# A change to a kernel

A Trainium2 kernel in raw Bass. Each change is traced through the code before it is run; then its result is given, and at the end why.

## The inputs

From the reference program:

~~~python
kernel_name = 'mk_vit_tower_d2_tok_img256_r4_c4d653'
~~~

The reference program's inputs, by name, type and shape:

~~~text
x: float32 [128, 1, 64, 64]
L0_tok_W: float32 [7, 64]
L0_tok_b: float32 [64]
L0_attn_Wk: float32 [64, 64]
L0_attn_bk: float32 [64]
L0_attn_Wq: float32 [64, 64]
L0_attn_bq: float32 [64]
L0_attn_Wv: float32 [64, 64]
L0_attn_bv: float32 [64]
L0_attn_Wr: float32 [64, 64]
L0_attn_br: float32 [64]
L0_ffn_gate_w: float32 [64, 16]
L0_ffn_gate_b: float32 [16]
L0_ffn_w1: float32 [16, 64, 128]
L0_ffn_w2: float32 [16, 64, 128]
L0_ffn_w3: float32 [16, 128, 64]
L1_attn_wqv_w: float32 [1536, 64]
L1_attn_wqv_b: float32 [1536]
L1_attn_wk: float32 [8, 64]
L1_attn_fanin_w: float32 [64, 64]
L1_attn_fanin_b: float32 [64]
L1_ffn_route_id: int32 [64]
L1_ffn_Wi: float32 [128, 64]
L1_ffn_bi: float32 [128]
L1_ffn_Wr: float32 [2, 16, 128, 128]
L1_ffn_br: float32 [2, 16, 128]
L1_ffn_Ws: float32 [2, 1, 128, 128]
L1_ffn_bs: float32 [2, 1, 128]
L1_ffn_Wo: float32 [64, 128]
L1_ffn_bo: float32 [64]
~~~

## The kernel

This version passes the check below. Parts that the changes do not touch are left out, as marked.

~~~python
from contextlib import ExitStack
import numpy as np
import concourse.bass as bass
from concourse import mybir
F32 = mybir.dt.float32
F16 = mybir.dt.float16
I32 = mybir.dt.int32
ALU = mybir.AluOpType
ACT = mybir.ActivationFunctionType
AX = mybir.AxisListType
P = 128
IMGS = 128
S = 64
D = 64
PAIRS = IMGS // 2
HEADS = 8
EXPERTS = 16
HID = 128
EPS = 1e-5
# ... lines 20 to 26 stand in the diff
LO_SCALE = 2048.0
KA = 96
QK = HEADS * D
def haar_rows(n):
    lo, hi = np.zeros((n // 2, n)), np.zeros((n // 2, n))
    for k in range(n // 2):
        lo[k, 2 * k] = lo[k, 2 * k + 1] = hi[k, 2 * k] = np.sqrt(0.5)
        hi[k, 2 * k + 1] = -np.sqrt(0.5)
    return lo, hi
def resize_rows(n, to=8):
    scale = n / to
    centre = (np.arange(to) + 0.5) * scale - 0.5
    w = np.maximum(0.0, 1.0 - np.abs(centre[:, None] - np.arange(n)[None, :]) / scale)
    return w / w.sum(1, keepdims=True)
def wavelet_operators():
    l1, h1 = haar_rows(64)
    l2, h2 = haar_rows(32)
    return np.stack([resize_rows(16) @ l2 @ l1, resize_rows(16) @ h2 @ l1, resize_rows(32) @ l1, resize_rows(32) @ h1])
MAPS = [(0, 0), (1, 0), (0, 1), (1, 1), (3, 2), (2, 3), (3, 3)]
def constants():
    ops = wavelet_operators()
    rows = np.zeros((2, 64, 4, 2, 8))
    for b in range(2):
        rows[b, :, :, b, :] = ops.transpose(2, 0, 1)
    cols = np.zeros((7, 2, 8, 2, 64))
    for m, (row, col) in enumerate(MAPS):
# ... lines 53 to 68 left out
    return {
# ... lines 70 to 72 left out
        "c_row": row_of.reshape(P, 2 * HEADS).astype(np.float32),
# ... lines 74 to 77 left out
def build(nc, a, out, scratch):
    with ExitStack() as ctx:
# ... lines 80 to 102 left out
        absd0 = sb("absd0", [P, NA * 1024])
# ... lines 104 to 110 left out
        absd1 = sb("absd1", [P, NA * 1024])
# ... lines 112 to 131 left out
        wk_diag = sb("wk_diag", [KA, HEADS, D])
# ... lines 133 to 135 left out
        row_of = sb("row_of", [P, 2 * HEADS])
        esum = sb("esum", [P, 2 * P])
        xs1 = sb("xs1", [P, 2 * D])
        xT1 = sb("xT1", [KA, 2, P])
# ... lines 140 to 147 left out
        attn = sb("attn", [P, S + 1, HEADS])
        zst = sb("zst", [P, 2, HEADS])
        expd = sb("expd", [P, HEADS, S + 1])
        attk = sb("attk", [P, HEADS, S])
        attq = sb("attq", [P, 4, P])
        vf = sb("vf", [P, 2, 2, 4, D])
        vb = sb("vb", [P, 2, HEADS, D])
# ... lines 155 to 187 left out
        abse = [t[:, NP * 1024:NA * 1024].rearrange("p (m n) -> p m n", m=4) for t in (absd0, absd1)]
# ... lines 189 to 201 left out
        X = {n: sem("d_" + n) for n in (
            "xs", "wk_in", "consts", "xT_ps", "xT_sb", "xTq", "q_ps", "k_ps", "qlo_ps", "klo_ps", "half", "tb0", "tb1",
            "diffD", "diffA", "red", "abs", "tree", "pooled", "e_ps", "esum", "et_ps", "etaken", "spread0", "spread1", "exp", "zr", "attk", "attq_ps", "attq",
            "o_ps", "tanh", "y", "yT_ps", "yT", "fan_ps", "hx", "sum", "vb_ps", "vb", "vf_ps", "vf")}
        mlp_in = sem("mlp_in")
        wc_ready = sem("wc_ready")
        M = {n: sem("e_" + n) for n in (
            "xT_ps", "xT", "h0_ps", "h0", "selp", "seld", "h1_ps", "h1", "h2_ps", "h2", "o_ps", "hb", "fin", "out")}
        block = ctx.enter_context(nc.Block())
        def layernorm_dve(dve, k):
# ... lines 212 to 217 left out
            dve.tensor_scalar(mean, total, 1.0 / D, None, ALU.mult).then_inc(step, 1)
            dve.wait_ge(step, 2)
            dve.tensor_tensor(x, h[:], mean.unsqueeze(2).to_broadcast([P, PAIRS, D]), ALU.subtract).then_inc(step, 1)
            dve.wait_ge(step, 3)
            dve.tensor_tensor(sq, x, x, ALU.mult).then_inc(step, 1)
# ... lines 223 to 225 left out
            dve.tensor_scalar(var, total, 1.0 / D, EPS, ALU.mult, ALU.add).then_inc(step, 1)
# ... lines 227 to 229 left out
            dve.tensor_tensor(t, r, r, ALU.mult).then_inc(step, 1)
            dve.wait_ge(step, 8)
            dve.tensor_tensor(t, t, var, ALU.mult).then_inc(step, 1)
            dve.wait_ge(step, 9)
            dve.tensor_scalar(t, t, -0.5, 1.5, ALU.mult, ALU.add).then_inc(step, 1)
            dve.wait_ge(step, 10)
            dve.tensor_tensor(r, r, t, ALU.mult).then_inc(step, 1)
            dve.wait_ge(step, 11)
            dve.tensor_tensor(x, x, r.unsqueeze(2).to_broadcast([P, PAIRS, D]), ALU.mult).then_inc(xn_ready[k], 1)
# ... lines 239 to 241 left out
        def layernorm_part(dve, c):
# ... lines 243 to 251 left out
            dve.tensor_scalar(mean, total, 1.0 / D, None, ALU.mult).then_inc(step, 1)
            dve.wait_ge(step, n + 2)
            dve.tensor_tensor(x, h[:, at, :], mean.unsqueeze(2).to_broadcast(wide), ALU.subtract).then_inc(step, 1)
            yield
            dve.wait_ge(step, n + 3)
            dve.tensor_tensor(squares, x, x, ALU.mult).then_inc(step, 1)
# ... lines 258 to 260 left out
            dve.tensor_scalar(var, total, 1.0 / D, EPS, ALU.mult, ALU.add).then_inc(step, 1)
# ... lines 262 to 265 left out
            dve.tensor_tensor(t, r, r, ALU.mult).then_inc(step, 1)
            dve.wait_ge(step, n + 8)
            dve.tensor_tensor(t, t, var, ALU.mult).then_inc(step, 1)
            dve.wait_ge(step, n + 9)
            dve.tensor_scalar(t, t, -0.5, 1.5, ALU.mult, ALU.add).then_inc(step, 1)
            dve.wait_ge(step, n + 10)
            dve.tensor_tensor(r, r, t, ALU.mult).then_inc(step, 1)
            yield
            dve.wait_ge(step, n + 11)
            dve.tensor_tensor(x, x, r.unsqueeze(2).to_broadcast(wide), ALU.mult).then_inc(xn_ready[3], 1)
            yield
        def select_weights(eng, g, js, done):
            if g >= 3:
                eng.wait_ge(M["h2"], 4 * (g - 2))
            for j in js:
                r = eng.value_load(route[0:1, 4 * g + j:4 * g + j + 1], min_val=0, max_val=EXPERTS - 1)
                op = eng.tensor_copy(wsel[g % 3][:, :, j, :].unsqueeze(2), wc[:, :, bass.ds(r, 1), :])
# ... lines 283 to 292 left out
        def _(sp):
# ... lines 294 to 298 left out
            for b in range(2):
# ... lines 300 to 304 left out
                sp.dma_start(bk2[at, :], a["L0_attn_bk"].unsqueeze(1)).then_inc(attn_in, 16)
                sp.dma_start(br2[at, :], a["L0_attn_br"].unsqueeze(1)).then_inc(attn_in, 16)
# ... lines 307 to 321 left out
            sp.dma_start(gate[D:D + 1, :], a["L0_ffn_gate_b"].unsqueeze(0)).then_inc(moe_in, 16)
# ... lines 323 to 326 left out
            sp.dma_start(wqv[D:D + 1, :], a["L1_attn_wqv_b"].unsqueeze(0)).then_inc(l1_in, 16)
            sp.dma_start(fan[0:D, :], a["fanin_t"]).then_inc(l1_in, 16)
            sp.dma_start(fan[D:D + 1, :], a["L1_attn_fanin_b"].unsqueeze(0)).then_inc(l1_in, 16)
            sp.dma_start(route[:], a["L1_ffn_route_id"].unsqueeze(0)).then_inc(l1_in, 16)
            sp.dma_start(wi[0:D, :], a["wi_t"]).then_inc(mlp_in, 16)
            sp.dma_start(wi[D:D + 1, :], a["L1_ffn_bi"].unsqueeze(0)).then_inc(mlp_in, 16)
            sp.wait_ge(w12_ready, 2)
            sp.dma_start(wc, a["wrb_t"]).then_inc(mlp_in, 16)
            sp.dma_start(ws[:], a["wsb_t"]).then_inc(mlp_in, 16)
            sp.dma_start(wo[:], a["wo_t"]).then_inc(mlp_in, 16)
            sp.dma_start(bo[:], a["L1_ffn_bo"].partition_broadcast(P)).then_inc(mlp_in, 16)
            def spread_gates(g, b, first):
                sp.wait_ge(C["gT"], g + 1)
                for k in range(8):
                    if not (first and k < 4):
                        sp.wait_ge(C["yw"], 8 * g + k - 3)
                    sp.dma_start(gB[0:64, k % 4, :],
                                 gT[2 * k:P:EXPERTS, b, :].unsqueeze(1).to_broadcast([8, 8, 512])).then_inc(C[f"gb{k % 4}"], 16)
            for b in range(2):
                spread_gates(b, b, b == 0)
            with sp.Fori(1, G4 // 2) as i:
                for b in range(2):
                    spread_gates(2 * i + b, b, False)
            sp.wait_ge(C["sum"], G4)
            sp.wait_ge(xn_ready[2], 1)
# ... lines 352 to 358 stand in the diff
                            sp.wait_ge(X["half"], 4 * p + 2 * kind + part + 1)
                        for half in range(2):
                            src = qk[64 * b + 32 * half:64 * b + 32 * half + 32, kind, part, :]
                            to = slice(64 * kind + 32 * part, 64 * kind + 32 * part + 32)
                            dst = blocks[to, b, :, half, :] if kind == 0 else blocks[to, b, half, :, :]
                            sp.dma_start(dst, src.unsqueeze(1).to_broadcast([32, 2, QK])).then_inc(X[f"tb{b}"], 16)
            def spread(p, odd, b, j, first):
                if j == 0:
                    sp.wait_ge(X["red"], ND * (2 * p + b) + 8)
                else:
                    sp.wait_ge(X["red"], ND * (2 * p + b + 1))
                    sp.wait_ge(X["pooled"], 2 * p + b + 1)
                    sp.wait_ge(X["etaken"], p + 1)
                if not first:
                    sp.wait_ge(X["exp"], p)
                sp.dma_start(attn[64 * b + 32 * j:64 * b + 32 * j + 32, 0:S, :].rearrange("p s h -> p (s h)"),
                             score[:, odd, b, P * j:P * j + P]).then_inc(X[f"spread{b}"], 16)
            def load_pair(at):
                sp.dma_start(xs1[:, 0:D].unsqueeze(1), xn[:, at, :]).then_inc(X["xs"], 16)
            def pair(q, odd, at, following):
                fill_blocks(q, 1, at == 0)
                if at >= 1:
                    for j in range(2):
                        for b in range(2):
                            spread(q - 1, 1 - odd, b, j, at == 1)
# ... lines 384 to 404 left out
        def _(pe):
# ... lines 406 to 575 left out
            def turn(p, at):
                if at >= 3:
                    pe.wait_ge(X["sum"], p - 3)
                if at == 2:
                    pe.wait_ge(X["etaken"], p - 2)
                pe.wait_ge(X["xs"], 16 * (p + 1))
                pe.transpose(ps[7][:, 0:P], xs1[:], ident[:]).then_inc(X["xT_ps"], 1)
# ... lines 583 to 590 left out
            def low(p, odd, kind):
                pe.wait_ge(X["half"], 4 * p + 2 * kind + 1)
                pe.matmul(ps[6], neg_eye[:], qk[:, kind, 0, :], start=False, stop=True, skip_group_check=True).then_inc(X["klo_ps" if kind else "qlo_ps"], 1)
            def values_b(p, odd, at):
                pe.wait_ge(X["half"], 4 * (p + 2))
                if at >= 3:
                    pe.wait_ge(X["attq"], p - 1)
                pe.matmul(ps[6], xT1[:, odd, :], wqv[:, 2 * QK:3 * QK], start=True, stop=True).then_inc(X["vb_ps"], 1)
            def values_f(p, odd):
                pe.wait_ge(X["vb"], p + 1)
                for image in range(2):
                    for half in range(2):
                        w = wqv[:, QK:2 * QK].rearrange("k (n o d) -> k n o d", o=2, d=D)[:, :, half, :]
                        mm = pe.matmul(ps[6][64 * half:64 * half + 64, 256 * image:256 * image + 256],
                                       xT1[:, odd, 64 * image:64 * image + 64], w, start=True, stop=True)
                mm.then_inc(X["vf_ps"], 1)
            def turn_attn(p):
                pe.wait_ge(X["attk"], p + 1)
                pe.wait_ge(X["half"], 4 * (p + 4))
                for n in range(4):
                    mm = pe.transpose(ps[6][:, P * n:P * n + P], attk[:, 2 * n:2 * n + 2, :].rearrange("p h s -> p (h s)"), ident[:])
                mm.then_inc(X["attq_ps"], 1)
            def attend(p, odd, part):
                if part == 0:
# ... lines 615 to 617 left out
                attend_part(p, odd, part)
            def attend_part(p, odd, part):
                if part == 0:
# ... lines 621 to 625 left out
                for n in range(4 * part - 4, 4 * part):
                    for image in range(2):
                        at = slice(64 * image, 64 * image + 64)
                        mm = pe.matmul(ps[7][at, P:P + D], attk[at, n, :], vb[at, odd, n, :], start=False, stop=(n == HEADS - 1))
                if part == 2:
                    mm.then_inc(X["o_ps"], 1)
            def turn_y(p):
                pe.wait_ge(X["y"], p + 1)
                pe.transpose(ps[7][:, 256:256 + P], osb[:, 1, :, :].rearrange("p a d -> p (a d)"), ident[:]).then_inc(X["yT_ps"], 1)
            def fan_in(p):
                pe.wait_ge(X["yT"], p + 1)
                pe.matmul(ps[7][:, 192:256], yT[:], fan[:], start=True, stop=True).then_inc(X["fan_ps"], 1)
            def sum_e(p, first, ahead=True):
                if ahead:
                    pe.wait_ge(X["xTq"], 2 * p + 6)
                pe.wait_ge(X["abs"], 4 * NA * (p + 1))
# ... lines 642 to 648 left out
            def turn_e(p):
                pe.wait_ge(X["esum"], p + 1)
                for g in range(2):
                    mm = pe.matmul(ps[7][:, 256 + 16 * g:272 + 16 * g], esum[:, P * g:P * g + P], row_of[:], start=True, stop=True)
                mm.then_inc(X["et_ps"], 1)
            def image(q, b, at, extra):
# ... lines 655 to 657 left out
                for k, path in enumerate(ORDERS[b]):
                    if path == "D":
                        if not (at == 0 and b == 0 and d < 2):
                            pe.wait_ge(X["red"], ND * s + d - 1)
                        unit, bank, done = 2 * d, 2 * (d % 2), "diffD"
                        d += 1
                    else:
                        for n in range(2):
                            if not (at == 0 and b == 0 and u == 0):
                                pe.wait_ge(X["abs"], 2 * NA * s + 2 * u + n - 1)
                            if path == "A":
                                unit = 2 * (ND + u) + n
                                mm = pe.matmul(ps[4 + n], pick[:, unit % 8, :], blocks[:, b, unit // 16, unit // 8 % 2, :],
                                               start=True, stop=True)
                            else:
                                for m in range(2):
                                    mm = pe.matmul(ps[4 + n][:, 256 * m:256 * m + 256],
                                                   blocks[:, b, 1, 1, P * (2 * n + m):P * (2 * n + m) + P],
                                                   pick[:, 6:8, :].rearrange("p a b -> p (a b)"), start=True, stop=True)
                            mm.then_inc(X["diffA"], 1)
                        u += 1
                        extra(b, k)
                        continue
                    for n in range(2):
                        mm = pe.matmul(ps[bank + n], pick[:, unit % 8 + n, :], blocks[:, b, unit // 16, unit // 8 % 2, :],
                                       start=True, stop=True)
                    mm.then_inc(X[done], 1)
                    extra(b, k)
# ... lines 686 to 711 stand in the diff
                                turn_attn(q - 2)
                            if k == 10:
                                attend(q - 2, odd, 0)
# ... lines 715 to 722 stand in the diff
            queries(0, 0)
            low(0, 0, 0)
            keys(0, 0)
            low(0, 0, 1)
            for q in range(4):
                pair(q, q % 2, q)
            with pe.Fori(2, PAIRS // 2) as i:
                for odd in range(2):
# ... lines 731 to 737 stand in the diff
            sum_e(last, False, False)
            turn_e(last)
            pe.wait_ge(X["etaken"], PAIRS)
            def last_turn(p):
                pe.wait_ge(X["attk"], p + 1)
                pe.wait_ge(X["vf"], PAIRS)
                for n in range(4):
                    mm = pe.transpose(ps[6][:, P * n:P * n + P], attk[:, 2 * n:2 * n + 2, :].rearrange("p h s -> p (h s)"), ident[:])
                mm.then_inc(X["attq_ps"], 1)
            def last_attend(p, odd):
                pe.wait_ge(X["sum"], p)
                pe.wait_ge(X["attq"], p + 1)
                for part in range(3):
                    attend_part(p, odd, part)
            def mlp_turn(g):
                pe.wait_ge(xn_ready[3], g // PARTS + 1)
                if g:
                    pe.wait_ge(M["xT"], g)
                for j in range(4):
                    m = 1 if j else 2
                    mm = pe.transpose(ps[0][0:D * m, P * j:P * j + P],
                                      xn[:, 4 * g + j:4 * g + j + m, :].rearrange("p n d -> p (n d)"), ident[:])
                mm.then_inc(M["xT_ps"], 1)
            def mlp_first(g):
                pe.wait_ge(M["xT"], g + 1)
# ... lines 763 to 775 left out
            def mlp_out(g):
# ... lines 777 to 781 left out
                mm.then_inc(M["o_ps"], 1)
            last_turn(last - 1)
            last_attend(last - 1, 0)
            turn_y(last - 1)
            fan_in(last - 1)
            last_turn(last)
            pe.wait_ge(mlp_in, MLP_IN)
            for i in range(G4 + 4):
# ... lines 790 to 801 left out
                if i == 1:
                    turn_y(last)
                if i == 2:
                    fan_in(last)
        @block.scalar
        def _(act):
# ... lines 808 to 820 left out
            nc.scalar.activation(w12_hi[:].rearrange("p w e n -> p (w e n)"), big2[:, 0:PAIRS * D], ACT.Copy, scale=W_SCALE).then_inc(w12_ready, 1)
# ... lines 822 to 870 left out
            def spread_gates(g, b, k, first):
                if not (first and k < 4):
                    act.wait_ge(C["yw"], 8 * g + k - 3)
                act.dma_start(gB[64:P, k % 4, :],
                              gT[2 * k + 1:P:EXPERTS, b, :].unsqueeze(1).to_broadcast([8, 8, 512])).then_inc(C[f"gb{k % 4}"], 16)
            def moe_group(g, b, first):
# ... lines 877 to 879 left out
                for k in range(8):
                    n = 8 * g + k
                    for e in range(2):
# ... lines 883 to 885 left out
                        nc.scalar.activation(silu[:, e, :], ps[e], ACT.Silu, scale=1.0 / W_SCALE).then_inc(C["silu"], 1)
# ... lines 887 to 890 left out
                    if k == 5:
                        act.wait_ge(C["gap"], g + 2)
                        nc.scalar.activation(gst[:, 5, :], gst[:, 4, :], ACT.Tanh, scale=0.5).then_inc(C["tanh"], 1)
# ... lines 894 to 897 left out
            nc.scalar.activation(gst[:, 5, :], gst[:, 4, :], ACT.Tanh, scale=0.5).then_inc(C["tanh"], 1)
# ... lines 899 to 905 left out
            def prepare_x(p, odd):
                act.wait_ge(X["xT_ps"], p + 1)
                nc.scalar.copy(xT1[0:D, odd, :], ps[7][0:D, 0:P]).then_inc(X["xT_sb"], 1)
                for image in range(2):
                    at = slice(64 * image, 64 * image + 64)
                    nc.scalar.copy(xTq[0:D, at].rearrange("d (i x t) -> d x i t", i=2, x=4),
                                   ps[7][0:D, at].rearrange("d (x i t) -> d x i t", x=4, i=2)).then_inc(X["xTq"], 1)
            def high_q(p, first):
                act.wait_ge(X["q_ps"], p + 1)
                if not first:
                    act.wait_ge(X["tb0"], FILL * p)
                    act.wait_ge(X["tb1"], FILL * p)
                nc.scalar.activation(qk[:, 0, 0, :], ps[6], ACT.Copy, scale=1.0 / LO_SCALE).then_inc(X["half"], 1)
            def high_k(p):
                act.wait_ge(X["k_ps"], p + 1)
                nc.scalar.activation(qk[:, 1, 0, :], ps[6], ACT.Copy, scale=1.0 / LO_SCALE).then_inc(X["half"], 1)
            def low(p, kind):
                act.wait_ge(X["klo_ps" if kind else "qlo_ps"], p + 1)
                nc.scalar.copy(qk[:, kind, 1, :], ps[6]).then_inc(X["half"], 1)
            def values_b(p, odd, first):
                act.wait_ge(X["vb_ps"], p + 1)
                if not first:
                    act.wait_ge(X["o_ps"], p - 1)
                nc.scalar.copy(vb[:, odd].rearrange("p h d -> p (h d)"), ps[6]).then_inc(X["vb"], 1)
            def values_f(p, odd):
                act.wait_ge(X["vf_ps"], p + 1)
                nc.scalar.copy(vf[:, odd].rearrange("p i n d -> p (i n d)"), ps[6]).then_inc(X["vf"], 1)
            def absolute(s, odd, u, q, first):
                for n in range(2):
                    act.wait_ge(X["diffA"], 2 * NA * s + 2 * u + n + 1)
                    if u == 0 and n == 0 and not first:
                        act.wait_ge(X["pooled"], s - 1)
                    if u == NP and n == 0 and not first:
                        act.wait_ge(X["e_ps"], q)
                    if u < NP:
                        nc.scalar.activation(absd[odd][:, 16 * u + 8 * n:16 * u + 8 * n + 8, :],
                                             ps[4 + n].rearrange("p (h w) -> p h w", w=D), ACT.Abs).then_inc(X["abs"], 1)
                    else:
                        nc.scalar.activation(abse[odd][:, 2 * n:2 * n + 2, :].rearrange("p m n -> p (m n)"), ps[4 + n],
                                             ACT.Abs).then_inc(X["abs"], 1)
            def copy_e(p):
                act.wait_ge(X["e_ps"], p + 1)
                act.wait_ge(X["et_ps"], p)
                nc.scalar.copy(esum[:], ps[7][:, 0:2 * P]).then_inc(X["esum"], 1)
            def take_e(p, odd, at):
                act.wait_ge(X["et_ps"], p + 1)
                if at >= 2:
                    for b in range(2):
                        act.wait_ge(X[f"spread{b}"], SPREAD * (p - 1))
                nc.scalar.copy(score[:, odd, :, 240:256].rearrange("p b (g h) -> p g b h", g=2),
                               ps[7][:, 256:288].rearrange("p (g b h) -> p g b h", g=2, b=2)).then_inc(X["etaken"], 1)
            def exponentials(p, part, first):
                if part == 0:
                    act.wait_ge(X["spread0"], SPREAD * (p + 1))
                    act.wait_ge(X["spread1"], SPREAD * (p + 1))
                    if not first:
                        act.wait_ge(X["attk"], p)
                        act.wait_ge(X["zr"], p)
                for n in range(2 * part, 2 * part + 2):
                    op = nc.scalar.activation(expd[:, n, :], attn[:, :, n], ACT.Exp, scale=-(float(D) ** -0.5),
# ... lines 966 to 971 stand in the diff
            def gate_o(p):
                act.wait_ge(X["o_ps"], p + 1)
                nc.scalar.activation(osb[:, 0, 0, :], ps[7][:, P:P + D], ACT.Tanh, scale=0.851).then_inc(X["tanh"], 1)
            def turned_y(p):
                act.wait_ge(X["yT_ps"], p + 1)
# ... lines 977 to 1018 stand in the diff
            high_q(0, True)
            low(0, 0)
            high_k(0)
            low(0, 1)
            for q in range(4):
                pair(q, q % 2, q)
            with act.Fori(2, PAIRS // 2) as i:
                for odd in range(2):
# ... lines 1027 to 1033 stand in the diff
            def root(c):
                act.wait_ge(ln_step[3], 11 * c + 6)
                at = slice(PAIRS // PARTS * c, PAIRS // PARTS * (c + 1))
                nc.scalar.activation(stat[:, 3, at], stat[:, 2, at], ACT.Sqrt).then_inc(ln_sd[3], 1)
            def mlp_turned(g):
                act.wait_ge(M["xT_ps"], g + 1)
                nc.scalar.copy(xT5[0:D, g % 2, :], ps[0][0:D, :]).then_inc(M["xT"], 1)
            def mlp_first(g):
                act.wait_ge(M["h0_ps"], g + 1)
                nc.scalar.activation(hm[:, 0, g % 2, :], ps[1], ACT.Relu).then_inc(M["h0"], 1)
            def mlp_layer(g, l):
                act.wait_ge(M[f"h{l + 1}_ps"], g + 1)
                if l and g >= 2:
                    act.wait_ge(M["o_ps"], g - 1)
# ... lines 1048 to 1058 stand in the diff
                if i % 4 == 2 and i // 4 + 1 < PARTS:
                    root(i // 4 + 1)
                if i < G4:
                    mlp_turned(i)
                if 1 <= i < G4 + 1:
                    mlp_first(i - 1)
                if 2 <= i < G4 + 2:
                    mlp_layer(i - 2, 0)
                if i >= 3:
                    mlp_layer(i - 3, 1)
                if i == 0:
                    gate_o(last)
                if i == 1:
                    turned_y(last)
        @block.vector
        def _(dve):
            dve.memset(kT[:], 0.0)
            dve.memset(attn[:, S, :], 0.0).then_inc(pads, 1)
            dve.memset(osb[:], 0.0).then_inc(pads, 1)
            dve.memset(xs1[:], 0.0).then_inc(pads, 1)
            dve.memset(pair_ones[:], 0.0).then_inc(pads, 1)
            dve.memset(xn[:, PAIRS:, :], 0.0).then_inc(pads, 1)
            for t in (xT4[D:KA, :], xT1[D:KA], xTq[D:KA, :], yT[D:KA, :], gate[D:KA, :], wqv[D:KA, :], fan[D:KA, :], wi[D:KA, :], xT5[D:KA]):
                dve.memset(t, 0.0).then_inc(pads, 1)
            dve.wait_ge(pads, 14)
            for t in (xT4[D:D + 1, :], xT1[D:D + 1], xTq[D:D + 1, :], yT[D:D + 1, :], xT5[D:D + 1]):
# ... lines 1085 to 1093 left out
            for u in range(8):
                dve.wait_ge(tok_ps, u + 1)
                dve.tensor_tensor(tok_rows[:, u, :].rearrange("p (c d) -> p c d", d=D),
                                  ps[4 + u % 2].rearrange("p (c d) -> p c d", d=D),
                                  tok_b[:].unsqueeze(1).to_broadcast([P, 8, D]), ALU.add).then_inc(tok_sb, 1)
# ... lines 1099 to 1102 left out
            dve.scalar_tensor_tensor(out=w12_lo[:].rearrange("p w e n -> p (w e n)"), in0=big2[:, 0:PAIRS * D], scalar=W_SCALE,
                                     in1=w12_hi[:].rearrange("p w e n -> p (w e n)"), op0=ALU.mult,
# ... lines 1105 to 1110 left out
            def linear_kmax(g):
# ... lines 1112 to 1115 left out
                dve.tensor_tensor(kexp[g % 2], kexp[g % 2], kmax.unsqueeze(2).to_broadcast([P, 8, D]),
                                  ALU.subtract).then_inc(B["kcen"], 1)
            def linear_qv(g):
# ... lines 1119 to 1121 left out
                for u in range(2):
                    dve.wait_ge(B["qv_ps"], 2 * g + u + 1)
                    dve.tensor_tensor(qv[g % 2][:, 2 * u:2 * u + 2, :, :].rearrange("p u a m -> p u (a m)"),
                                      ps[1 + u].rearrange("p (u n) -> p u n", u=2),
                                      bqv[:].rearrange("p a b d -> p (a b d)").unsqueeze(1).to_broadcast([P, 2, 256]),
# ... lines 1127 to 1143 left out
            for g in range(G8):
# ... lines 1145 to 1149 left out
                for j in range(8):
                    if j % 4 == 0:
                        dve.wait_ge(B["ctx_ps"], 2 * g + j // 4 + 1)
                    op = dve.scalar_tensor_tensor(out=ctx_bd[:, j, :], in0=ps[5 + j // 4][:, P * (j % 4):P * (j % 4) + P],
                                                  scalar=kst[:, g % 2, 2, j:j + 1], in1=same_head[:], op0=ALU.mult, op1=ALU.mult)
# ... lines 1155 to 1171 left out
            def gating(g, b):
# ... lines 1173 to 1175 left out
                ranks = rank[:].unsqueeze(1).to_broadcast(spread)
# ... lines 1177 to 1181 left out
                def wide(v):
                    return v.unsqueeze(2).to_broadcast(spread)
# ... lines 1184 to 1188 left out
                after(dve.tensor_tensor(t, t, ranks, ALU.mult))
# ... lines 1190 to 1193 left out
                after(dve.scalar_tensor_tensor(out=two, in0=one, scalar=-1e30, in1=logit[:], op0=ALU.mult, op1=ALU.add))
# ... lines 1195 to 1198 left out
                after(dve.tensor_tensor(t, t, ranks, ALU.mult))
# ... lines 1200 to 1206 left out
                after(dve.tensor_tensor(t, t, wide(th), ALU.mult))
# ... lines 1208 to 1212 left out
                dve.tensor_scalar(disp[:, b], one.unsqueeze(2).to_broadcast([P, 4, 8, EXPERTS]), 0.5, None, ALU.mult).then_inc(C["disp"], 1)
                assert n[0] == GATE
                yield
            def weigh(g, b, k, at):
# ... lines 1217 to 1226 left out
                dve.tensor_tensor(out, ps[4 + k % 2], gB[:, k % 4, :], ALU.mult).then_inc(C["yw"], 1)
# ... lines 1228 to 1231 left out
            def moe_group(g, b, last, at):
                gates = None
                for k in range(8):
                    n = 8 * g + k
                    for e in range(2):
# ... lines 1237 to 1240 left out
                        dve.scalar_tensor_tensor(out=hid[:, 2 * (k % 2) + e, :], in0=ps[2 + e], scalar=1.0 / W_SCALE,
                                                 in1=silu[:, e, :], op0=ALU.mult, op1=ALU.mult).then_inc(C["hid"], 1)
# ... lines 1243 to 1269 left out
            dve.tensor_scalar(neg_eye[:], ident[:], -LO_SCALE, None, ALU.mult).then_inc(X["consts"], 1)
            dve.wait_ge(l1_in, L1_IN)
            dve.tensor_scalar(wqv[:, 0:QK], wqv[:, 0:QK], LO_SCALE, None, ALU.mult).then_inc(X["consts"], 1)
            dve.wait_ge(X["wk_in"], 16)
            dve.scalar_tensor_tensor(out=wk_diag[0:D], in0=wk_b, scalar=LO_SCALE,
                                     in1=ident[0:D, 0:D].unsqueeze(1).to_broadcast([D, HEADS, D]),
                                     op0=ALU.mult, op1=ALU.mult).then_inc(X["consts"], 1)
            def reciprocals(p):
                dve.wait_ge(X["exp"], p + 1)
                dve.wait_ge(X["attk"], p)
                dve.reciprocal(zst[:, 1, :], zst[:, 0, :]).then_inc(X["zr"], 1)
            def gated(p):
                dve.wait_ge(X["tanh"], p + 1)
                dve.wait_ge(X["o_ps"], p + 1)
                dve.scalar_tensor_tensor(out=osb[:, 1, 0, :], in0=osb[:, 0, 0, :], scalar=1.0, in1=ps[7][:, P:P + D],
                                         op0=ALU.add, op1=ALU.mult).then_inc(X["y"], 1)
            def finish(p, slot):
                dve.wait_ge(X["fan_ps"], p + 1)
                dve.tensor_tensor(h[:, slot, :], ps[7][:, 192:256].unsqueeze(1), h[:, slot, :], ALU.add).then_inc(X["sum"], 1)
            def reduce(s, odd, b, d):
                dve.wait_ge(X["diffD"], ND * s + d + 1)
                bank = 2 * (d % 2)
                dve.tensor_reduce(score[:, odd, b, 16 * d:16 * d + 16],
                                  pp[:, bank:bank + 2, :].rearrange("p n (h w) -> p (n h) w", w=D), AX.X, ALU.add,
                                  apply_absolute_value=True).then_inc(X["red"], 1)
            def pair(q, odd, slot, at):
                for b in range(2):
                    if at >= 2:
# ... lines 1298 to 1310 stand in the diff
            with dve.Fori(2, PAIRS // 2) as i:
# ... lines 1312 to 1318 stand in the diff
            dve.tensor_reduce(score[:, 1, 1, 16 * ND:16 * ND + 16 * NP], absd[1], AX.X, ALU.add).then_inc(X["pooled"], 1)
            def add_output(g):
                dve.wait_ge(M["o_ps"], g + 1)
                dve.wait_ge(M["hb"], g // PARTS + 1)
                hg = h[:, 4 * g:4 * g + 4, :]
                dve.tensor_tensor(hg, ps[4][:, 0:4 * D].rearrange("p (n d) -> p n d", d=D), hg, ALU.add).then_inc(M["fin"], 1)
            dve.wait_ge(wc_ready, 4)
            norm = layernorm_part(dve, 0)
            next(norm)
            gated(last - 1)
            next(norm)
            select_weights(dve, 0, (3,), "seld")
            reciprocals(last)
            next(norm)
            finish(last - 1, slice(last - 1, last))
            next(norm)
            select_weights(dve, 1, (3,), "seld")
            gated(last)
            for i in range(G4 + 4):
                if 3 <= i < G4 + 1:
                    select_weights(dve, i - 1, (3,), "seld")
                if i >= 4:
                    add_output(i - 4)
                if i < 4 * (PARTS - 1):
                    if i % 4 == 0:
                        norm = layernorm_part(dve, i // 4 + 1)
                    next(norm)
                if i == 1:
                    finish(last, slice(last, last + 1))
        @block.gpsimd
        def _(pool):
            def linear_q(g, step, stat, op, done):
                pool.wait_ge(B[step], g + 1)
                qq = qv[g % 2][:, :, 0, :].rearrange("p u (n k) -> p u n k", k=8)
                nc.gpsimd.tensor_tensor(qq, qq, qst[:, g % 2, stat].unsqueeze(3).to_broadcast([P, 4, 16, 8]), op).then_inc(B[done], 1)
            for g in range(G8):
                linear_q(g, "qmax", 0, ALU.subtract, "qcen")
                linear_q(g, "qrec", 2, ALU.mult, "qnorm")
# ... lines 1357 to 1370 left out
            load_x(1, slice(4, 8), False)
            for b in range(2):
                moe_group(b, b, slice(4 * b + 8, 4 * b + 12))
            with pool.Fori(1, G4 // 2) as i:
                for b in range(2):
                    moe_group(2 * i + b, b, bass.ds(8 * i + 4 * b + 8, 4))
            pool.wait_ge(mlp_in, MLP_IN)
            pool.wait_ge(l1_in, L1_IN)
            for l in range(2):
                nc.gpsimd.tensor_tensor(ws[:, l, 0:HID], ws[:, l, 0:HID], ident[:], ALU.add).then_inc(wc_ready, 1)
            pool.wait_ge(wc_ready, 2)
            for l in range(2):
                nc.gpsimd.tensor_tensor(wc[:, l], wc[:, l], ws[:, l, :].unsqueeze(1).to_broadcast([P, EXPERTS, HID + 1]),
                                        ALU.add).then_inc(wc_ready, 1)
            pool.wait_ge(xn_ready[2], 1)
            nc.gpsimd.tensor_tensor(h[:], h[:], xn[:, 0:PAIRS, :], ALU.add).then_inc(X["hx"], 1)
            def batch(s, p, odd, b, at):
                x = absd[b]
                pool.wait_ge(X["abs"], 2 * NA * s + 2 * NP)
                for m, w in enumerate((32, 16, 8, 4, 2)):
                    if m:
                        pool.wait_ge(X["tree"], 5 * s + m)
                    nc.gpsimd.tensor_tensor(x[:, :, 0:w], x[:, :, 0:w], x[:, :, w:2 * w], ALU.add).then_inc(X["tree"], 1)
                pool.wait_ge(X["tree"], 5 * s + 5)
                if at >= 2:
# ... lines 1396 to 1412 stand in the diff
            with pool.Fori(2, PAIRS // 2) as i:
# ... lines 1414 to 1420 stand in the diff
                nc.gpsimd.tensor_tensor(hc, hc, bo[:].unsqueeze(1).to_broadcast([P, PAIRS // PARTS, D]), ALU.add).then_inc(M["hb"], 1)
# ... lines 1422 to 1428 stand in the diff
                    output_bias(g // 4 + 1)
def kernel(**inputs):
    import concourse.bacc as bacc
    from concourse.bass_utils import run_bass_kernel_spmd
    f = {n: np.ascontiguousarray(v) for n, v in inputs.items()}
    x = f.pop("x").reshape(PAIRS, 2, 64, 64).transpose(1, 2, 0, 3).reshape(P, PAIRS, 64)
    f["x_rows"] = np.ascontiguousarray(x)
    for new, old in (("wk0_t", "L0_attn_Wk"), ("wq0_t", "L0_attn_Wq"), ("wv0_t", "L0_attn_Wv"), ("wr0_t", "L0_attn_Wr")):
        f[new] = np.ascontiguousarray(f.pop(old).T)
    f["wqv_t"] = np.ascontiguousarray(f.pop("L1_attn_wqv_w").T)
    f["fanin_t"] = np.ascontiguousarray(f.pop("L1_attn_fanin_w").T)
    f["wi_t"] = np.ascontiguousarray(f.pop("L1_ffn_Wi").T)
    f["wo_t"] = np.ascontiguousarray(f.pop("L1_ffn_Wo").T)
    f["wrb_t"] = np.concatenate([f.pop("L1_ffn_Wr").transpose(3, 0, 1, 2), f.pop("L1_ffn_br").transpose(2, 0, 1)[..., None]], 3)
    f["wsb_t"] = np.concatenate([f.pop("L1_ffn_Ws")[:, 0].transpose(2, 0, 1), f.pop("L1_ffn_bs")[:, 0].T[..., None]], 2)
    f.update(constants())
    nc = bacc.Bacc("TRN2", target_bir_lowering=False, num_devices=1)
    a = {n: nc.dram_tensor("in_" + n, v.shape, mybir.dt.from_np(v.dtype), kind="ExternalInput").ap() for n, v in f.items()}
    out = nc.dram_tensor("out", (IMGS, S, D), F32, kind="ExternalOutput").ap()
    scratch = nc.dram_tensor("token_rows", (IMGS * S, D), F32, kind="Internal").ap()
    build(nc, a, out, scratch)
    r = run_bass_kernel_spmd(nc, [{"in_" + n: v for n, v in f.items()}], core_ids=[0])
    return r.results[0]["out"]
~~~

## The check

Each version is built for the chip and then run in the instruction-level simulator with its race detector on. The run must end, and the outputs must be finite and agree with the reference within bounds. A version can fail by a data race, a semaphore race, a deadlock, NaN or inf, wrong values, a read of memory that it has not written, or a refusal by the build. The simulator fills memory that was never written with NaN and refuses most reads of bytes that still belong to an earlier tile.

## Change 1, to the kernel above

~~~diff
--- before.py
+++ after.py
@@ -20,7 +20,7 @@
 G4 = PAIRS // 4
 PARTS = 4
 G8 = PAIRS // 8
-ORDERS = ("DADADADDADDDADDE", "DDADADDADADDADDE")
+ORDERS = ("DADADDADDADDADED", "DADDADADDADDADDE")
 ND, NP = ORDERS[0].count("D"), ORDERS[0].count("A")
 NA = NP + 1
 W_SCALE = 64.0
@@ -352,7 +352,10 @@
             sp.dma_start(wk_b, a["L1_attn_wk"].partition_broadcast(D)).then_inc(X["wk_in"], 16)
             def fill_blocks(p, b, first):
                 if not first:
-                    sp.wait_ge(X["diffA"], 2 * NA * (2 * (p - 1) + b + 1))
+                    if b == 0:
+                        sp.wait_ge(X["diffD"], ND * (2 * (p - 1) + 1))
+                    else:
+                        sp.wait_ge(X["diffA"], 2 * NA * (2 * (p - 1) + 2))
                 for kind in range(2):
                     for part in range(2):
                         if b == 0:
@@ -686,26 +689,24 @@
             def pair(q, odd, at):
                 def extra(b, k):
                     if b == 0:
-                        if k == 4 and at >= 3:
-                            turn_y(q - 3)
-                        if k == 6 and at >= 3:
-                            fan_in(q - 3)
+                        if k == 1 and at >= 1:
+                            values_b(q - 1, 1 - odd, at)
+                        if k == 3 and at >= 1:
+                            values_f(q - 1, 1 - odd)
+                        if k == 4:
+                            turn(q + 1, at)
                         if k == 7 and at >= 1:
-                            values_f(q - 1, 1 - odd)
-                        if k == 8:
-                            turn(q + 1, at)
-                        if k == 10 and at >= 1:
                             sum_e(q - 1, at == 1)
-                        if k == 12:
+                        if k == 10:
                             queries(q + 1, at)
+                        if k == 13 and at >= 1:
+                            turn_e(q - 1)
                         if k == 15:
                             low(q + 1, 1 - odd, 0)
-                            if at >= 1:
-                                turn_e(q - 1)
                     else:
-                        if k == 0:
+                        if k == 2:
                             keys(q + 1, 1 - odd)
-                        if k == 3:
+                        if k == 5:
                             low(q + 1, 1 - odd, 1)
                         if at >= 2:
                             if k == 7:
@@ -715,8 +716,10 @@
                                 attend(q - 2, odd, 1)
                             if k == 11:
                                 attend(q - 2, odd, 2)
-                if at >= 1:
-                    values_b(q - 1, 1 - odd, at)
+                            if k == 14:
+                                turn_y(q - 2)
+                if at >= 3:
+                    fan_in(q - 3)
                 for b in range(2):
                     image(q, b, at, extra)
             turn(0, 0)
@@ -731,7 +734,6 @@
                     pair(2 * i + odd, odd, 4)
             last = PAIRS - 1
             values_b(last, 1, 4)
-            turn_y(last - 2)
             values_f(last, 1)
             fan_in(last - 2)
             pe.wait_ge(X["sum"], last - 1)
@@ -966,6 +968,15 @@
                                               accum_out=zst[:, 0, n:n + 1])
                 if part == 3:
                     op.then_inc(X["exp"], 1)
+            def normalise(p, part, first):
+                if part == 0:
+                    act.wait_ge(X["zr"], p + 1)
+                    if not first:
+                        act.wait_ge(X["o_ps"], p)
+                for n in range(4 * part, 4 * part + 4):
+                    op = nc.scalar.activation(attk[:, n, :], expd[:, n, 0:S], ACT.Copy, scale=zst[:, 1, n:n + 1])
+                if part:
+                    op.then_inc(X["attk"], 1)
             def turned_attn(p):
                 act.wait_ge(X["attq_ps"], p + 1)
                 nc.scalar.copy(attq[:].rearrange("p a b -> p (a b)"), ps[6]).then_inc(X["attq"], 1)
@@ -977,42 +988,46 @@
                 nc.scalar.activation(yT[0:D, :], ps[7][0:D, 256:256 + P], ACT.Copy, scale=0.5).then_inc(X["yT"], 1)
             def pair(q, odd, at):
                 s, first = 2 * q, at == 0
+                absolute(s, 0, 0, q, first)
                 if at >= 1:
                     values_b(q - 1, 1 - odd, at < 3)
-                absolute(s, 0, 0, q, first)
                 absolute(s, 0, 1, q, first)
-                if at >= 3:
-                    turned_y(q - 3)
+                prepare_x(q + 1, 1 - odd)
+                if at >= 2:
+                    normalise(q - 2, 0, at == 2)
                 absolute(s, 0, 2, q, first)
                 if at >= 1:
                     values_f(q - 1, 1 - odd)
-                prepare_x(q + 1, 1 - odd)
+                    copy_e(q - 1)
                 absolute(s, 0, 3, q, first)
-                if at >= 1:
-                    copy_e(q - 1)
+                if at >= 2:
+                    normalise(q - 2, 1, at == 2)
                 absolute(s, 0, 4, q, first)
-                high_q(q + 1, False)
-                low(q + 1, 0)
-                absolute(s, 0, 5, q, first)
                 if at >= 1:
                     take_e(q - 1, 1 - odd, at - 1)
-                high_k(q + 1)
+                high_q(q + 1, False)
+                absolute(s, 0, 5, q, first)
+                low(q + 1, 0)
                 s += 1
                 absolute(s, 1, 0, q, first)
+                high_k(q + 1)
                 absolute(s, 1, 1, q, first)
                 low(q + 1, 1)
                 absolute(s, 1, 2, q, first)
                 if at >= 2:
                     turned_attn(q - 2)
+                if at >= 1:
+                    for part in range(2):
+                        exponentials(q - 1, part, at == 1)
                 absolute(s, 1, 3, q, first)
                 if at >= 1:
-                    for part in range(3):
+                    for part in range(2, 4):
                         exponentials(q - 1, part, at == 1)
                 if at >= 2:
                     gate_o(q - 2)
                 absolute(s, 1, 4, q, first)
-                if at >= 1:
-                    exponentials(q - 1, 3, at == 1)
+                if at >= 2:
+                    turned_y(q - 2)
                 absolute(s, 1, 5, q, first)
             act.wait_ge(pads, PADS)
             prepare_x(0, 0)
@@ -1027,7 +1042,6 @@
                     pair(2 * i + odd, odd, 4)
             last = PAIRS - 1
             values_b(last, 1, False)
-            turned_y(last - 2)
             values_f(last, 1)
             copy_e(last)
             take_e(last, 1, 4)
@@ -1048,11 +1062,15 @@
                 for j in range(4):
                     nc.scalar.activation(hm[:, l + 1, g % 2, P * j:P * j + P], ps[2 + l][:, P * j:P * j + P], ACT.Relu,
                                          bias=wsel[g % 3][:, l, j, HID:HID + 1]).then_inc(M[f"h{l + 1}"], 1)
+            normalise(last - 1, 0, False)
+            normalise(last - 1, 1, False)
             turned_attn(last - 1)
             gate_o(last - 1)
             turned_y(last - 1)
             for part in range(4):
                 exponentials(last, part, False)
+            normalise(last, 0, False)
+            normalise(last, 1, False)
             root(0)
             turned_attn(last)
             for i in range(G4 + 3):
@@ -1298,13 +1316,12 @@
                         dve.wait_ge(X[f"spread{b}"], SPREAD * (q - 1))
                     for d in range(ND):
                         reduce(2 * q + b, odd, b, d)
-                        if b == 0 and d == 3:
-                            if at >= 3:
-                                finish(q - 3, slot)
-                            if at >= 2:
-                                reciprocals(q - 2)
+                        if b == 0 and d == 0 and at >= 3:
+                            finish(q - 3, slot)
                         if b == 1 and d == 7 and at >= 2:
                             gated(q - 2)
+                        if b == 1 and d == 9 and at >= 1:
+                            reciprocals(q - 1)
             dve.wait_ge(X["hx"], 1)
             for q in range(4):
                 pair(q, q % 2, slice(q - 3, q - 2), q)
@@ -1312,7 +1329,6 @@
                 for odd in range(2):
                     pair(2 * i + odd, odd, bass.ds(2 * i + odd - 3, 1), 4)
             last = PAIRS - 1
-            reciprocals(last - 1)
             finish(last - 2, slice(last - 2, last - 1))
             dve.wait_ge(X["pooled"], 2 * last + 1)
             dve.wait_ge(X["abs"], 2 * NA * (2 * last + 1) + 2 * NP)
@@ -1396,17 +1412,9 @@
                     pool.wait_ge(X[f"spread{b}"], SPREAD * (p - 1))
                 nc.gpsimd.tensor_tensor(score[:, odd, b, 16 * ND:16 * ND + 16 * NP].unsqueeze(2), x[:, :, 0:1], x[:, :, 1:2],
                                         ALU.add).then_inc(X["pooled"], 1)
-            def normalise(p, first):
-                pool.wait_ge(X["zr"], p + 1)
-                if not first:
-                    pool.wait_ge(X["o_ps"], p)
-                nc.gpsimd.tensor_tensor(attk[:], expd[:, :, 0:S], zst[:, 1, :].unsqueeze(2).to_broadcast([P, HEADS, S]),
-                                        ALU.mult).then_inc(X["attk"], 1)
             def pair(q, odd, at):
                 if at >= 1:
                     batch(2 * q - 1, q - 1, 1 - odd, 1, at - 1)
-                if at >= 2:
-                    normalise(q - 2, at == 2)
                 batch(2 * q, q, odd, 0, at)
             for q in range(4):
                 pair(q, q % 2, q)
@@ -1414,7 +1422,6 @@
                 for odd in range(2):
                     pair(2 * i + odd, odd, 4)
             last = PAIRS - 1
-            normalise(last - 1, False)
             def output_bias(c):
                 pool.wait_ge(ln_step[3], 11 * c + 3)
                 hc = h[:, PAIRS // PARTS * c:PAIRS // PARTS * (c + 1), :]
@@ -1422,7 +1429,6 @@
             pool.wait_ge(wc_ready, 4)
             select_weights(pool, 0, (0, 1, 2), "selp")
             output_bias(0)
-            normalise(last, False)
             for g in range(1, G4):
                 select_weights(pool, g, (0, 1, 2), "selp")
                 if g % 4 == 2 and g // 4 + 1 < PARTS:
~~~

### Trace

1. The hunks, in order.
- `ORDERS`: new path strings; ND, NP, NA derive from them. Image 0 now ends in D.
- `fill_blocks` (SP): for `b == 0` the guard becomes `diffD`; for b=1 it stays `diffA`.
- PE `extra`: values_b, values_f, turn, sum_e, queries, turn_e, keys, low and turn_y move. Banks 6 and 7.
- PE pair head: fan_in(q-3) replaces values_b; the epilogue loses turn_y(61).
- ACT: new `normalise` (expd, zst -> attk, inc `attk`); pair body reordered; turned_y(q-2) moved into the pair; epilogue gains normalise(62) and normalise(63).
- DVE: finish moves to d==0, reciprocals(q-1) to b=1 d==9; the epilogue loses reciprocals(62).
- Pool: `normalise` and its three calls are removed.

2. Counts of the strings. "DADADDADDADDADED": D at 0,2,4,5,7,8,10,11,13,15 = 10, A at 1,3,6,9,12 = 5, E at 14. "DADDADDADADDADDE": D at 0,2,3,5,6,8,10,11,13,14 = 10, A at 1,4,7,9,12 = 5, E at 15. ND=10, NP=5, NA=6 as before. E comes after all five A, so u=5 when E runs and `absolute(...,5,...)` still matches it.

3. Does the SP guard cover every reader of `blocks[.., 0]`? For p=1 it waits diffD >= 10, for p=q+1 it waits 10*(2q+1), the count after image 2q. The D at k=15 is the last matmul of that image. The Trainium skill's TensorE page says matmuls start and complete in program order, so the E at k=14 is finished too. For b=1 E is still last. Closed.

4. Bank 6 in a middle pair q. PE order: values_b(q-1) k1, values_f(q-1) k3, queries(q+1) k10, low 0 k15; then b=1: keys k2, low 1 k5, turn_attn(q-2) k7. values_b waits half >= 4(q+1), exactly the total at pair start, and attq >= q-2, so the copy of turn_attn(q-3) is done. values_f waits vb >= q. The two `low` matmuls use start=False; nothing else writes bank 6 between k10 and k15 or between k2 and k5, so the accumulation bits survive. turn_attn waits half >= 4(q+2). The waits of queries and keys are left out, but their order relative to values_f and low is unchanged.

5. Is xT1 overwritten early? prepare_x(q+1, 1-odd) writes the slot that values_b(q-1) and values_f(q-1) read. It waits xT_ps >= q+2, incremented by turn at k4, behind values_f at k3 in PE order. vb and vf slots are last read by attend(q-3); ACT's values_b waits o_ps >= q-2 before both copies. At at=1 and 2 there is no earlier user.

6. Bank 7 with every reader, since a bank conflict counts. Middle pair:
- fan_in(q-3) waits yT >= q-2: turned_y(q-3) ran in pair q-1. Earlier readers gate_o and gated(q-3) finished before turn_y, which waits `y`.
- turn(q+1) waits sum >= q-2, which is finish(q-3).
- sum_e(q-1) waits xTq >= 2(q-1)+6 = 2q+4: prepare_x(q+1) brings it to 2(q+2). All bank reads of prepare_x precede that count on a FIFO engine.
- turn_e waits esum >= q.
- attend(q-2): its own waits are partly omitted, yet attention needs turned attq from ACT, which follows take_e(q-1) in ACT order, and `last_attend` shows the wait on attq in the same form. The omitted lines are unchanged.
- turn_y(q-2) at k14 waits y >= q-1; gated waits tanh >= q-1, so both readers are finished.
First trips: at=2, turn(3) waits etaken >= 1, take_e(0). At at=3 sum >= 1 follows yT, which follows take_e(1) on ACT. No start=True on bank 7 lies between attend parts at k10 and k11.

7. `normalise` on ACT. Producer of expd is ACT itself, so a same-engine read needs a semaphore: zr >= p+1 follows DVE's wait exp >= p+1, set by the last exponential. zst[:,1] comes from the same zr. Overwriting attk waits o_ps >= p, attend(p-1). The increment sits on n=7 of part 1; ACT is strict FIFO, so part 0 is covered. Copy with a [P,1] scale: the ScalarE page allows scale as a per-partition pointer, and out [P,64], in [P,64] agree. The old product is reproduced.

8. Can expd or zst be overwritten early? exponentials(q-1) waits attk >= q-1 and zr >= q-1: normalise(q-2) and reciprocals(q-2) are earlier. reciprocals(q-1) waits attk >= q-1, so zst[:,1] has been used.

9. Deadlock in b=0. PE A(u) needs absolute(u-1) done. ACT: abs0, values_b (k1), abs1, prepare_x (k4), normalise 0, abs2 (k6), values_f (k3), copy_e (k7), abs3 (k9), normalise 1, abs4 (k12), take_e (k13), high_q (k10), abs5 (k14), low (k15). PE k7 needs prepare_x; k13 needs copy_e; k14 needs abs4; k15 needs high_q, placed before abs5. Each arrow points backwards. The load for turn(q+1) is in omitted SP lines; the spreads need etaken, which needed the turn before the change too, so that load already had to precede them.

10. Deadlock in b=1. high_k needs k2; PE k4 needs only abs0, ahead of high_k; low needs k5; turn_attn k7 needs attk >= q-1, produced in b=0. exponentials(q-1) wait for spreads, whose etaken = q is already made in b=0. gate_o precedes abs4; gated waits on DVE after d7. PE k14 needs only reduce d7 before issuing, then turn_y waits `y`. turned_y sits before abs5, and E is k15, behind turn_y. reciprocals after d9 wait for exp, which PE k14 does not block.

11. Trips at the edge: q=0 skips all old work. q=1 runs reciprocals(0) with exp >= 1, attk >= 0. q=2 runs normalise(0), turn_y(0). q=3 runs fan_in(0), finish(0). q=63 runs turn_y(61), reciprocals(62).

12. Epilogue. fan_in(61) has yT >= 62; finish(61) gives sum 62. normalise(62) needs zr 63, made in pair 63, and o_ps 62. Then last_turn, last_attend, gated(62), turn_y, exponentials(63). normalise(63) needs zr 64 and o_ps 63. Question: root(0) is now behind normalise(63); does DVE need root before reciprocals(63)? DVE calls `next(norm)` twice before it. Four calls per part imply four yields; three are printed. Lines 258-260 match the three of 223-225, and 262-265 has one line more than 227-229, so the fourth yield stands most plausibly before the wait for the square root. The root is then needed only on the third call, after reciprocals(63). The ACT loop also issues `root` at i % 4 == 2, the third slot. No cycle.

13. Pool without normalise(63): select_weights(1..2) may run earlier. They write wsel, whose declaration is left out. Its own guards, wc_ready and M["h2"], remain. No printed line aliases it with attention storage. output_bias(0) still waits ln_step >= 3. Pool's batches keep their waits on abs, tree and spread.

14. No fault is found. The riskiest new access is ACT's write of attk in normalise, closed by `act.wait_ge(X["o_ps"], p)` and, for its inputs, `act.wait_ge(X["zr"], p + 1)`. The residual risk is the omitted yield placement and possible wsel aliasing. Forecast: the version passes.

Verdict before the run: it passes the check (chance of passing: 85 in 100).

### Result

The version passed the check. It also gave the right result on a Trainium2 chip.

## Why change 1 passed

A near version failed with a data race:

~~~text
RaceCondition: Single-core race (core 0)
WRITE(xT1) without proper synchronization with prior op READ(xT1) which is PE instruction #2040, but this WRITE is only synchronized with PE instructions through #2036.
Prior Instruction I-2072 :  PE Matmult out=[dt.float32@pp_set+265216:[[4096, 64], [1, 256]]] in=[dt.float32@wqv_set+576:[[1536, 96], [128, 4], [1, 64]], dt.float32@xT1_set:[[256, 96], [1, 64]]] start_tensor_calc=True stop_tensor_calc=True tile_size=(128, 64) tile_position=(0, 64) 
Current Instruction I-4505 : ACT TensorCopy wait:S[d_xT_ps]>=3 out=[dt.float32@xT1_set:[[256, 64], [1, 128]]] in=[dt.float32@pp_set+3584:[[4096, 64], [1, 128]]]  update:S[d_xT_sb]++1
~~~

From that version to this one:

~~~diff
--- before.py
+++ after.py
@@ -692,8 +692,8 @@
                         if k == 1 and at >= 1:
                             values_b(q - 1, 1 - odd, at)
-                        if k == 3:
+                        if k == 3 and at >= 1:
+                            values_f(q - 1, 1 - odd)
+                        if k == 4:
                             turn(q + 1, at)
-                        if k == 4 and at >= 1:
-                            values_f(q - 1, 1 - odd)
                         if k == 7 and at >= 1:
                             sum_e(q - 1, at == 1)
~~~

The easiest break is the reuse of `xT1`. In pair q, `values_f(q - 1, 1 - odd)` on PE reads the slot that `prepare_x(q + 1, 1 - odd)` on ACT overwrites. ACT's only wait there is `act.wait_ge(X["xT_ps"], p + 1)`, met by the transpose in `turn(q + 1, at)`. It covers the reads only if PE issues them before that transpose. Here `values_f` is at k == 3 and `turn` at k == 4. The rule that matmuls complete in program order is the Trainium skill's (TensorE page), so the increment implies that the reads are over.

The near version had `turn` at k == 3 and `values_f` at k == 4. ACT's later wait on `vf_ps` stands behind `prepare_x`, so it protects nothing. The message shows this pair: the ACT copy waits `S[d_xT_ps]>=3`, which is `turn(2)` in q = 1, and is ordered only through PE #2036. The matmul #2040 reads slot 0 at `tile_position=(0, 64)`, the half = 1, image 0 product of `values_f(0)`. The near version was not run on a chip.

The other large move also holds: `normalise` on ACT waits `zr` for its inputs and `o_ps` before it overwrites `attk`.

The trace in hindsight. The forecast was right. Step 5 decided it: it names `xT1`, the `xT_ps` wait and "behind values_f at k3 in PE order", the order that the near version lacks. The recounts agree: 10 D and 5 A in both strings, `half` >= 4(q+1) in `values_b`, `xTq` >= 2q+4 in `sum_e`, and reduce d7 as the one that the last D of image 1 needs. Step 12 guessed the place of a left-out yield; steps 6, 9 and 13 leaned on left-out waits, loads or the `wsel` declaration. The simulator and chip results settle that the epilogue ends with right values, so neither doubt led to a failure.

To carry over. When PE work is reordered around a transpose whose semaphore releases an overwrite on another engine, check that every PE read of the overwritten slot is issued before the incrementing instruction.
